# A change to a kernel

A Trainium2 kernel in raw Bass. Each change is traced through the code before it is run; then its result is given, and at the end why.

## The inputs

From the reference program:

~~~python
kernel_name = 'mk_flamingo_gated_d1_seqx_r8_4a3276'
~~~

The reference program's inputs, by name, type and shape:

~~~text
x: float32 [8, 128, 256]
ctx_2048: float32 [8, 128, 256]
g_xattn: float32 [1]
g_ffn: float32 [1]
L0_xattn_wq: float32 [256, 256]
L0_xattn_bq: float32 [256]
L0_xattn_wkv: float32 [512, 256]
L0_xattn_bkv: float32 [512]
L0_xattn_wp: float32 [256, 256]
L0_xattn_bp: float32 [256]
L0_ffn_gate_weight: float32 [64, 256]
L0_ffn_Wg: float32 [64, 176, 256]
L0_ffn_Wu: float32 [64, 176, 256]
L0_ffn_Wd: float32 [64, 256, 176]
L0_ffn_Sg: float32 [352, 256]
L0_ffn_Su: float32 [352, 256]
L0_ffn_Sd: float32 [256, 352]
~~~

## The kernel

This version passes the check below. Parts that the changes do not touch are left out, as marked.

~~~python
import concourse.bass as bass
from concourse import mybir
from contextlib import ExitStack
import numpy as np
P = 128
TILES, TOK, D = 8, 128, 256
T = TILES * TOK
HALF = T // 2
KC = D // P
HEADS, DH = 16, 16
VW = 32
ROWG = 4
HPC = HEADS // KC
EXPERTS, GROUPS, TOPG, TOPK = 64, 8, 3, 6
GSIZE = EXPERTS // GROUPS
CAP = 96
M = 176
MR = M - P
WG = 2 * M
ODD_AT = 64
MAINW = KC * WG + D
# ... lines 22 to 30 stand in the diff
NORM2 = ((0, 4), (4, 7), (7, 8))
H_BANK = (0, 1, 4, 5)
V_BANK = (4, 6, 7, 4)
UNIT_BUF = 4
ST_BANK = 2
Y_BANK = (7,) * (TILES - 2) + (5, 5)
RING = 8
# ... lines 38 to 46 stand in the diff
MARK, CHOSEN = 1.0, 2.0
SCALE = 1.0 / float(np.sqrt(DH))
def gated_block(nc, a, out):
    f32, bf16, u32 = mybir.dt.float32, mybir.dt.bfloat16, mybir.dt.uint32
    ALU, ACT, AX = mybir.AluOpType, mybir.ActivationFunctionType, mybir.AxisListType
    ctx = ExitStack()
    with ctx:
        def sb(name, shape, dt=f32):
            return ctx.enter_context(nc.sbuf_tensor(name, shape, dt))
        def sem(name):
            return ctx.enter_context(nc.semaphore(name))
# ... lines 58 to 64 stand in the diff
                at[0] += n
                return arena[0:parts, at[0] - n:at[0]]
            return cut
        stream = sb("stream", [P, 20 * T])
        cut = carver(stream)
        cut(20 * T - 10 * T)
        kEO = cut(KC * TILES * 2 * TOK).rearrange("p (c b j t) -> p c b j t", c=KC, b=TILES, j=2)
        qT = cut(KC * T).rearrange("p (c t) -> p c t", c=KC)
        probs = [cut(HEADS * TOK) for _ in range(2)]
        cut = carver(stream)
        wmain, wrem = [], []
        for _ in range(2):
            wmain += [cut(MAINW) for _ in range(RING)]
# ... lines 78 to 84 stand in the diff
        w_rows, w_fix = [cut(4 * D).rearrange("p (c h) -> p c h", c=4) for _ in range(2)]
        wkv = cut(KC * 2 * D).rearrange("p (k h) -> p k h", k=KC)
        vpad = cut(TILES * HEADS * VW).rearrange("p (b h e) -> p b h e", b=TILES, h=HEADS)
        headsT = [cut(4 * TOK) for _ in range(2)]
        cut = carver(scratch)
        sact = cut(3 * T)
        sgate = [cut(512) for _ in range(2)]
        key, key2 = [cut(HALF) for _ in range(2)]
        lists = cut(2 * EXPERTS, CAP)
        first, once = [cut(CAP, CAP) for _ in range(2)]
        slots = cut(EXPERTS, CAP)
        cut(T - 3 * EXPERTS - 2 * CAP)
        overT = cut(T, EXPERTS)
        logit, pexp, over = [cut(TILES * EXPERTS).rearrange("p (b e) -> p b e", b=TILES) for _ in range(3)]
        eout = cut(TILES * (EXPERTS + 8 - TOPK)).rearrange("p (b e) -> p b e", b=TILES)
        sup = [cut(512) for _ in range(2)]
        cut = carver(scratch)
        orow = [cut(D, CAP) for _ in range(OBUF)]
        gxT = [cut(KC * CAP).rearrange("p (k t) -> p k t", k=KC) for _ in range(2)]
# ... lines 104 to 116 stand in the diff
        wqT = sb("wqT", [P, KC, D])
        wpT = sb("wpT", [P, KC, D], bf16)
# ... lines 119 to 124 left out
        negmaxT = [sb(f"negmaxT{i}", [P, TOK], bf16) for i in range(2)]
        pick = sb("pick", [P, HEADS], bf16)
        kbias = sb("kbias", [P, KC, 2])
        rden = sb("rden", [P, 2, HEADS])
        ident = sb("ident", [P, P])
# ... lines 130 to 135 stand in the diff
        parity = slotc[:, 2 + EXPERTS:]
        tokv = xn[:, 0:4].rearrange("p b h -> p (b h)").rearrange("p (i t) -> p i t", i=2)
        zeros = sb("zeros", [P, 2 * ROW])
        stat = sb("stat", [P, TILES, 6])
        mv = sb("mv", [P, TILES, 2])
        veps = sb("veps", [P, TILES])
# ... lines 142 to 166 left out
        gout = sb("gout", [P, TILES, GROUPS + 8 - TOPG])
        gcap = sb("gcap", [P, TILES, GROUPS])
# ... lines 169 to 178 stand in the diff
        sgu = sb("sgu", [P, KC, 2, MS])
        sdn = sb("sdn", [P, 3, D])
        gw = [sb(f"gw{i}", [CAP, 1]) for i in range(4)]
        psum = ctx.enter_context(nc.psum_tensor("psum", [P, 8, 512], f32))
        bank = [psum[:, i] for i in range(8)]
        got_x, got_x2, got_w, got_w2, got_ctx, got_ctx2, got_kv, got_small, got_const, got_gate, got_tokv, got_shared, got_reverse = [
            sem(n) for n in ("got_x", "got_x2", "got_w", "got_w2", "got_ctx", "got_ctx2", "got_kv", "got_small", "got_const", "got_gate",
                             "got_tokv", "got_shared", "got_reverse")]
        got_main = [sem(f"got_main{r}") for r in range(2 * RING)]
# ... lines 188 to 198 stand in the diff
            sem(n) for n in ("mv_done", "bn_done", "bn2_done", "veps_done", "rstd_done", "nmr_done", "xn_done")]
        xq_done, xqT_psum, xqT_done = sem("xq_done"), sem("xqT_psum"), sem("xqT_done")
        w_done, w_psum, wT_done = sem("w_done"), sem("w_psum"), sem("wT_done")
        unit_psum, unit_done, odd_done, kbias_done = [sem(n) for n in ("unit_psum", "unit_done", "odd_done", "kbias_done")]
        v_psum, v_done = sem("v_psum"), sem("v_done")
        vpad_zero, headsT_done, heads_psum = sem("vpad_zero"), sem("headsT_done"), sem("heads_psum")
        s_psum, max_done, split_done, nm_psum, nm_done, st_psum, exp_done, pv_psum, norm_done, oq_done, att_chain, ors_done, round_done = [
            sem(n) for n in ("s_psum", "max_done", "split_done", "nm_psum", "nm_done", "st_psum", "exp_done",
                             "pv_psum", "norm_done", "oq_done", "att_chain", "ors_done", "round_done")]
        oT_psum, oT_done, y_psum, y1_done, x2_done = [
            sem(n) for n in ("oT_psum", "oT_done", "y_psum", "y1_done", "x2_done")]
        h_done, hT_psum, hT_done, logit_psum, shift_done, pexp_done = [
            sem(n) for n in ("h_done", "hT_psum", "hT_done", "logit_psum", "shift_done", "pexp_done")]
# ... lines 212 to 218 stand in the diff
        sg_psum, sgate_done, sact_done, sd_psum, base_done = [
            sem(n) for n in ("sg_psum", "sgate_done", "sact_done", "sd_psum", "base_done")]
# ... lines 221 to 229 stand in the diff
        def rem_slot(j):
            return j if j < PAIRS else PAIRS + j % PAIRS
        units = [("k", 0, 0), ("k", 1, 0), ("q", 0, 0), ("q", 1, 0), ("k", 0, 1), ("k", 1, 1), ("q", 0, 1), ("q", 1, 1)]
        token_rows = lambda t, n: t.rearrange("(a p) h -> p a h", p=P)[:, n]
        block = ctx.enter_context(nc.Block())
        @block.sync
        def _(sp):
            sp.dma_start(x[:, 0:4], a["x"][:, 0:4]).then_inc(got_x, 16)
            sp.dma_start(x[:, 4:8], a["x"][:, 4:8]).then_inc(got_x2, 16)
            sp.dma_start(w_rows[:, 0:2], a["w_rows"][:, 0:2]).then_inc(got_w, 16)
            sp.dma_start(wkv[:, :, 0:D], a["wkv"][:, :, 0:D]).then_inc(got_kv, 16)
            sp.dma_start(ctxT[:, :, 0:512], a["ctxT"][:, :, 0:512]).then_inc(got_ctx, 16)
            sp.dma_start(ctxT[:, :, 512:T], a["ctxT"][:, :, 512:T]).then_inc(got_ctx2, 16)
            sp.dma_start(w_rows[:, 2:4], a["w_rows"][:, 2:4]).then_inc(got_w2, 16)
            sp.dma_start(wkv[:, :, D:2 * D], a["wkv"][:, :, D:2 * D]).then_inc(got_w2, 16)
            sp.dma_start(gateT[:], a["gateT"]).then_inc(got_gate, 16)
            sp.dma_start(reverse[:], a["reverse"]).then_inc(got_reverse, 16)
            sp.wait_ge(pool_set, 1)
            sp.dma_start(table[T:ROWS].rearrange("(p a) h -> p (a h)", p=P), zeros[:]).then_inc(table_out, 16)
            sp.dma_start(sgu[:], a["sgu"]).then_inc(got_shared, 16)
            sp.dma_start(sdn[:, 0:2], a["sdn"][0:2 * P].rearrange("(c p) h -> p c h", p=P)).then_inc(got_shared, 16)
            sp.dma_start(sdn[0:SCH[2][1], 2], a["sdn"][2 * P:MS]).then_inc(got_shared, 16)
            def load(e, r):
                sp.dma_start(wmain[r], a["wmain"][e]).then_inc(got_main[r], 16)
            def load_rem(j, r):
                sp.dma_start(wrem[r], a["wrem"][j]).then_inc(got_rem[r], 16)
            for e in range(RING):
# ... lines 257 to 262 stand in the diff
            for e in range(RING, 2 * RING):
                load(e, e)
                if e % 2:
                    load_rem(e // 2, e // 2)
            for b in range(0, TILES, 2):
                sp.wait_ge(wrow_done, 1 + b // 4)
                for n in (b, b + 1):
                    sp.dma_start(table[P * n:P * n + P], rows[:, n]).then_inc(table_out, 16)
            with sp.Fori(0, LAPS) as lap:
                for r in range(RING):
                    if r % 2 == 0:
                        sp.wait_ge(down_psum, lap * PAIRS + (PAIRS + r // 2 + 1))
                        sp.nop(nofuse=True)
                    e = bass.ds(lap * RING + (2 * RING + r), 1)
                    load_from = a["wmain"][e].squeeze(0)
                    sp.dma_start(wmain[RING + r], load_from).then_inc(got_main[RING + r], 16)
# ... lines 279 to 295 stand in the diff
            g.memset(zeros[:], 0.0).then_inc(pool_set, 1)
            g.memset(vpad, 0.0).then_inc(vpad_zero, 1)
            pool.wait_ge(vpad_zero, 1)
            g.memset(vpad[:, :, :, DH:DH + 1], 1.0).then_inc(vpad_zero, 1)
            g.memset(neghalf[:], -0.5).then_inc(pool_set, 1)
            g.memset(onesb[:], 1.0).then_inc(pool_set, 1)
            g.memset(onesf[:], 1.0).then_inc(pool_set, 1)
            for i in range(2):
                g.memset(negmaxT[i][:], 0.0).then_inc(pool_set, 1)
            g.memset(gbest[:], MARK).then_inc(pool_set, 1)
            g.memset(gtop[:], MARK).then_inc(pool_set, 1)
            g.memset(cand[:], MARK).then_inc(pool_set, 1)
            g.memset(etop[:], MARK).then_inc(pool_set, 1)
            pool.wait_ge(veps_done, 1)
            pool.wait_ge(pool_set, 2)
            g.tensor_tensor(rstd[:], veps[:], neghalf[:], ALU.pow).then_inc(rstd_done, 1)
# ... lines 312 to 317 stand in the diff
                g.tensor_tensor(x[:, b], x[:, b], bvp[:, 1], ALU.add).then_inc(xp_done, 1)
            def residual(m):
                pool.wait_ge(y1_done, m + 1)
                g.tensor_tensor(x[:, m], xq[:, m], x[:, m], ALU.add).then_inc(x2_done, 1)
            def heads_to_int(b):
                pool.wait_ge(ors_done, b + 1)
                g.tensor_scalar(xn[:, b], xq[:, b], ors[:, b:b + 1], ROUND, ALU.mult, ALU.add).then_inc(round_done, 1)
                pool.wait_ge(round_done, b + 1)
                g.tensor_scalar(oq[:, b], xn[:, b], ROUND, None, ALU.subtract).then_inc(oq_done, 1)
            def norm2_rstd(i):
                n = slice(*NORM2[i])
# ... lines 329 to 331 left out
            for b in range(1, TILES):
                if b >= 3:
                    residual(b - 3)
# ... lines 335 to 347 stand in the diff
            residual(TILES - 1)
            norm2_rstd(2)
            def shared_hidden(u):
# ... lines 351 to 354 left out
                g.tensor_tensor(sact[0:n, c * T + 512 * h:c * T + 512 * h + 512], sgate[u % 2][0:n], sup[u % 2][0:n], ALU.mult).then_inc(sact_done, 1)
            for u in range(3):
                shared_hidden(u)
            for i, t in enumerate((first, once)):
# ... lines 359 to 384 stand in the diff
                    pool.wait_ge(gw_done, e + 1)
                    gather(e + GBUF)
# ... lines 387 to 389 left out
        def _(act):
            s = nc.scalar
            act.dma_start(bqk[:], a["bqk"]).then_inc(got_small, 16)
            act.dma_start(gates[:], a["gates"].broadcast_to([P, 2])).then_inc(got_small, 16)
            for i, t in enumerate((ident, before)):
                act.dma_start(t[:], a["consts"][:, P * i:P * i + P]).then_inc(got_const, 16)
            act.dma_start(slotc[:], a["consts"][:, 2 * P:]).then_inc(got_const, 16)
            for i in range(2):
                act.dma_start(bvp[:, i], a["bvp"][i:i + 1].broadcast_to([P, D])).then_inc(got_small, 16)
            def unit_out(u):
# ... lines 400 to 403 left out
                else:
                    s.activation(kEO[:, c, 4 * half:4 * half + 4, 0], bank[u % UNIT_BUF].rearrange("p (b t) -> p b t", b=4), ACT.Identity,
                                 bias=kbias[:, c, 0:1], scale=parity[:, 0:1]).then_inc(unit_done, 1)
            def normalise(b):
                s.activation(xn[:, b], x[:, b], ACT.Identity, bias=nmr[:, b:b + 1], scale=rstd[:, b:b + 1]).then_inc(xn_done, 1)
            def xq_across(j):
                act.wait_ge(xqT_psum, j + 1)
                s.activation(xqT[:, :, 256 * j:256 * j + 256], bank[6 + j % 2][:].rearrange("p (k t) -> p k t", k=KC), ACT.Copy).then_inc(xqT_done, 1)
# ... lines 412 to 422 left out
            s.activation(wqT[:].rearrange("p k (c o) -> p c k o", c=2), bank[4].rearrange("p (c k o) -> p c k o", c=2, k=KC), ACT.Copy).then_inc(wT_done, 1)
# ... lines 424 to 433 left out
            s.activation(wpT[:].rearrange("p k (c o) -> p c k o", c=2), bank[5][:, 0:256].bitcast(bf16).rearrange("p (c k o) -> p c k o", c=2, k=KC), ACT.Copy).then_inc(wT_done, 1)
            def negmax_across(b):
# ... lines 436 to 438 left out
                s.activation(negmaxT[b % 2][:], bank[7][:, 256:256 + TOK // 2].bitcast(bf16), ACT.Copy).then_inc(nm_done, 1)
            def heads_out(b):
# ... lines 441 to 443 left out
                s.activation(headsT[b % 2], bank[6], ACT.Copy).then_inc(headsT_done, 1)
            def heads_row(m):
                act.wait_ge(oT_psum, m + 1)
                s.activation(oT[m % 2][:], bank[6][:, 0:TOK].bitcast(bf16).rearrange("p (k t) -> p k t", k=KC), ACT.Copy).then_inc(oT_done, 1)
            def second_norm(b):
                s.activation(rows[:, b, 0:D], x[:, b], ACT.Identity, bias=nmr[:, b:b + 1], scale=rstd[:, b:b + 1]).then_inc(h_done, 1)
            def h_across(j):
                act.wait_ge(hT_psum, j + 1)
                s.activation(hT[:, :, 256 * j:256 * j + 256], bank[H_BANK[j]][:].rearrange("p (k t) -> p k t", k=KC), ACT.Copy).then_inc(hT_done, 1)
            def silu_gate(u):
                act.wait_ge(sg_psum, u + 1)
                if u >= 2:
                    act.wait_ge(sact_done, u - 1)
                n = SCH[u % 3][1]
                s.activation(sgate[u % 2][0:n], bank[2 * (u % 2)][0:n], ACT.Silu).then_inc(sgate_done, 1)
                s.activation(sup[u % 2][0:n], bank[2 * (u % 2) + 1][0:n], ACT.Copy).then_inc(sup_done, 1)
# ... lines 460 to 466 left out
            act.wait_ge(pool_set, 6)
# ... lines 468 to 498 left out
            h_across(3)
            exponentials(1)
# ... lines 501 to 508 stand in the diff
            for j in range(2):
                act.wait_ge(overT_psum, j + 1)
                s.activation(overT[:, 512 * j:512 * j + 512], bank[7][0:EXPERTS], ACT.Copy).then_inc(overT_done, 1)
# ... lines 512 to 515 left out
            def remainder(e, r):
                rows_at = ODD_AT * (r % 2)
                act.wait_ge(hidT_psum, e + 1)
# ... lines 519 to 527 stand in the diff
                if q:
                    remainder(j * 2 - 1, 2 * q - 1)
                silu_of(j * 2 + 1, 2 * q + 1)
                remainder(j * 2, 2 * q)
                if q:
                    rows_out(j - 1, q - 1, free)
# ... lines 534 to 540 left out
        def _(dve):
            v = nc.vector
            chain = [0]
            def link(ins):
                chain[0] += 1
                ins.then_inc(dve_chain, 1)
                dve.wait_ge(dve_chain, chain[0])
            def odd_out(u):
                what, c, half = units[u]
                dve.wait_ge(unit_done, u + 1)
                v.tensor_scalar(kEO[:, c, 4 * half:4 * half + 4, 1], bank[u % UNIT_BUF].rearrange("p (b t) -> p b t", b=4),
                                parity[:, 1:2], kbias[:, c, 1:2], ALU.mult, ALU.add).then_inc(odd_done, 1)
            def stats(b, done):
                v.bn_stats(stat[:, b], x[:, b]).then_inc(done, 1)
            def norm_scalars(done, base, meanwhile=lambda: None):
# ... lines 556 to 558 left out
                link(i)
                v.tensor_scalar(veps[:], mv[:, :, 1], EPS, None, ALU.add).then_inc(veps_done, 1)
                meanwhile()
                dve.wait_ge(rstd_done, base)
                v.scalar_tensor_tensor(out=nmr[:], in0=mv[:, :, 0], scalar=-1.0, in1=rstd[:], op0=ALU.mult, op1=ALU.mult).then_inc(nmr_done, 1)
            def fix_weights(i):
                link(v.tensor_reduce(wamax[:, i:i + 2], w_rows[:, i:i + 2], AX.X, ALU.max, apply_absolute_value=True))
                link(v.tensor_scalar(wsc[:, i:i + 2], wamax[:, i:i + 2], 1.0 / 127.0, 1e-8, ALU.mult, ALU.max))
                link(v.reciprocal(wrs[:, i:i + 2], wsc[:, i:i + 2]))
                for j in (i, i + 1):
                    last = v.tensor_scalar(w_fix[:, j], w_rows[:, j], wrs[:, j:j + 1], ROUND, ALU.mult, ALU.add)
                link(last)
            def wq_fixed():
                dve.wait_ge(got_w, 16)
                fix_weights(0)
                for i in range(2):
                    v.tensor_scalar(w_rows[:, i], w_fix[:, i], ROUND, wsc[:, i:i + 1], ALU.subtract, ALU.mult).then_inc(w_done, 1)
# ... lines 576 to 584 left out
            def quantise(half):
                for b in range(4 * half, 4 * half + 4):
                    i = v.tensor_scalar(xn[:, b], xn[:, b], qrs[:, b:b + 1], ROUND, ALU.mult, ALU.add)
                    if b % 2:
                        link(i)
                        for n in (b - 1, b):
                            v.tensor_scalar(xq[:, n], xn[:, n], ROUND, qsc[:, n:n + 1], ALU.subtract, ALU.mult).then_inc(xq_done, 1)
# ... lines 592 to 598 left out
            def values_of(j):
                dve.wait_ge(v_psum, j + 1)
                for b in (2 * j, 2 * j + 1):
                    v.tensor_tensor(vpad[:, b, :, 0:DH], bank[V_BANK[j]][:, D * (b % 2):D * (b % 2) + D].rearrange("p (h d) -> p h d", h=HEADS),
                                    bvp[:, 0].rearrange("p (h d) -> p h d", h=HEADS), ALU.add).then_inc(v_done, 1)
            dve.wait_ge(got_small, 64)
            dve.wait_ge(got_const, 48)
            v.tensor_tensor(kbias[:], bqk[:, 2:4].unsqueeze(2).broadcast_to([P, KC, 2]), parity.unsqueeze(1).broadcast_to([P, KC, 2]), ALU.mult).then_inc(kbias_done, 1)
            v.tensor_reduce(pick[:], ident[:].rearrange("p (i h) -> p h i", h=HEADS), AX.X, ALU.max).then_inc(consts_b, 1)
# ... lines 608 to 615 left out
            v.tensor_scalar(bvp[:, 1], bvp[:, 1], tg[:, 0:1], None, ALU.mult).then_inc(tbp_done, 1)
# ... lines 617 to 621 left out
            for i in range(2):
                v.tensor_scalar(wp_int[:, i], w_fix[:, 2 + i], ROUND, None, ALU.subtract).then_inc(w_done, 1)
                v.tensor_scalar(wdiag[:, i], ident[:], wsc[:, 2 + i:3 + i], None, ALU.mult).then_inc(w_done, 1)
# ... lines 625 to 627 left out
            def maximum(b, i):
                dve.wait_ge(s_psum, b + 1)
                v.tensor_reduce(rowmax[:, b % 2, HPC * i:HPC * (i + 1)].rearrange("p (r n) -> p r n", r=2),
                                psum[:, 2 * i:2 * i + 2].rearrange("p r (n m) -> p r n m", m=TOK), AX.X, ALU.max).then_inc(max_done, 1)
            def split_max(b):
# ... lines 633 to 635 left out
                v.tensor_scalar(negmax[:, u, :, 0:HEADS], four_times, -1.0, None, ALU.mult).then_inc(split_done, 1)
                dve.wait_ge(split_done, 2 * b + 1)
                v.scalar_tensor_tensor(out=negmax[:, u, :, HEADS:2 * HEADS], in0=four_times, scalar=-1.0, in1=negmax[:, u, :, 0:HEADS],
                                       op0=ALU.mult, op1=ALU.subtract).then_inc(split_done, 1)
# ... lines 640 to 642 left out
            def heads_normalised(b, u):
# ... lines 644 to 646 left out
                v.tensor_tensor(xq_flat[:, bass.ds(b * D, D)].rearrange("p (h d) -> p h d", h=HEADS), heads_out[:, :, 0:DH],
                                rden[:, u].unsqueeze(2).broadcast_to([P, HEADS, DH]), ALU.mult).then_inc(norm_done, 1)
            def heads_scale(b):
                one = bass.ds(b, 1)
                dve.wait_ge(norm_done, b + 1)
                v.tensor_reduce(oamax[:, one], xq_flat[:, bass.ds(b * D, D)], AX.X, ALU.max, apply_absolute_value=True).then_inc(att_chain, 1)
                dve.wait_ge(att_chain, STEPS * b + 2)
                v.tensor_scalar(osc[:, one], oamax[:, one], 1.0 / 127.0, 1e-8, ALU.mult, ALU.max).then_inc(att_chain, 1)
# ... lines 655 to 660 left out
            def project(m):
                dve.wait_ge(y_psum, m + 1)
                v.scalar_tensor_tensor(out=xq_flat[:, bass.ds(m * D, D)], in0=bank[Y_BANK[m]][:, 0:D], scalar=osc[:, bass.ds(m, 1)],
                                       in1=wscale[:], op0=ALU.mult, op1=ALU.mult).then_inc(y1_done, 1)
            def stats2(m):
                dve.wait_ge(x2_done, m + 1)
                v.bn_stats(stat_flat[:, bass.ds(m * 6, 6)], x_flat[:, bass.ds(m * D, D)]).then_inc(bn2_done, 1)
            def norm2_veps(i):
# ... lines 669 to 673 left out
                v.tensor_scalar(veps[:, n], mv[:, n, 1], EPS, None, ALU.add).then_inc(veps_done, 1)
            def norm2_nmr(i):
                n = slice(*NORM2[i])
                dve.wait_ge(rstd_done, 2 + i)
                v.scalar_tensor_tensor(out=nmr[:, n], in0=mv[:, n, 0], scalar=-1.0, in1=rstd[:, n], op0=ALU.mult, op1=ALU.mult).then_inc(nmr_done, 1)
# ... lines 679 to 703 left out
            def best_experts(half):
# ... lines 705 to 712 left out
                v.tensor_scalar(sel[:, n], eout[:, n, 0:EXPERTS], CHOSEN, None, ALU.is_equal).then_inc(sel_done, 1)
            def weights(half):
# ... lines 715 to 719 left out
                v.scalar_tensor_tensor(out=rows[:, n, D:ROW], in0=eout[:, n, 0:EXPERTS], scalar=CHOSEN, in1=pexp[:, n],
                                       op0=ALU.is_equal, op1=ALU.mult).then_inc(wrow_done, 1)
# ... lines 722 to 745 left out
            v.tensor_scalar(wscale[:], bank[5][:, 256:512], tg[:, 0:1], None, ALU.mult).then_inc(wT_done, 1)
# ... lines 747 to 756 left out
            v.tensor_scalar(xn[:, b], xq[:, b], ors[:, b:b + 1], ROUND, ALU.mult, ALU.add).then_inc(round_done, 1)
            dve.wait_ge(round_done, b + 1)
            v.tensor_scalar(oq[:, b], xn[:, b], ROUND, None, ALU.subtract).then_inc(oq_done, 1)
            dve.wait_ge(pool_set, 10)
# ... lines 761 to 775 left out
            best_groups(1)
            candidates(1)
# ... lines 778 to 786 stand in the diff
                if 8 * r + 8 < CAP:
                    link(v.match_replace(key, order[:, 8 * r:8 * r + 8], key, 0.0))
            def add_shared(j):
                dve.wait_ge(sd_psum, SD_ORDER.index(j) + 1)
                for b in (2 * j, 2 * j + 1):
                    v.scalar_tensor_tensor(out=x[:, b], in0=bank[SD_BANK[j]][:, D * (b % 2):D * (b % 2) + D], scalar=tg[:, 1:2],
                                           in1=x[:, b], op0=ALU.mult, op1=ALU.add).then_inc(base_done, 1)
# ... lines 794 to 796 left out
            v.scalar_tensor_tensor(out=over, in0=pos_bank, scalar=CAP - 1.0, in1=rows[:, :, D:ROW], op0=ALU.is_ge, op1=ALU.mult).then_inc(over_done, 1)
            for r in range(1, CAP // 8):
                round_(r)
# ... lines 800 to 806 stand in the diff
            v.tensor_copy(lists, bank[7][0:CAP, 0:2 * EXPERTS]).then_inc(lists_done, 1)
            dve.wait_ge(slot_psum, 1)
            choice, other = [bank[7][0:CAP, 256 + EXPERTS * i:256 + EXPERTS * (i + 1)] for i in range(2)]
# ... lines 810 to 820 stand in the diff
                dve.wait_ge(gT_psum, e + 1)
                v.tensor_copy(gxT[r % 2], bank[r % 2][:, 0:KC * CAP].rearrange("p (k t) -> p k t", k=KC)).then_inc(gxT_done, 1)
            def token_weights(e, r):
                v.tensor_scalar(gw[r % 4][:], gx[r % GBUF][:, bass.ds(e + D, 1)], slotc[0:CAP, 0:1], slotc[0:CAP, 1:2], ALU.mult, ALU.add).then_inc(gw_done, 1)
            def hidden(e, r):
                dve.wait_ge(silu_done, e + 1)
                dve.wait_ge(gw_done, e + 1)
                v.scalar_tensor_tensor(out=hid[r % 2], in0=silu[r % 2], scalar=gw[r % 4][:], in1=bank[2 + r % 2][0:CAP, M:2 * M],
                                       op0=ALU.mult, op1=ALU.mult).then_inc(hid_done, 1)
# ... lines 830 to 851 left out
            for j in range(FIRST):
                pair(j, j, True)
# ... lines 854 to 871 stand in the diff
            def unit(u):
                what, c, h = units[u]
# ... lines 874 to 887 left out
            def xq_across(j):
# ... lines 889 to 891 left out
                for k in range(KC):
                    for b in (2 * j, 2 * j + 1):
                        last = t.transpose(bank[6 + j % 2][:, 256 * k + P * (b % 2):256 * k + P * (b % 2) + P], xq[:, b, P * k:P * k + P], ident[:])
# ... lines 895 to 901 left out
            for c in range(2):
                for k in range(KC):
                    last = t.transpose(bank[4][:, 256 * c + P * k:256 * c + P * k + P], w_rows[:, c, P * k:P * k + P], ident[:])
# ... lines 905 to 979 left out
            def negmax_across(b):
# ... lines 981 to 983 left out
                t.transpose(bank[7][:, 256:256 + TOK // 2].bitcast(bf16), negmax[:, b % 2].rearrange("p r h -> p (r h)"), identb[:]).then_inc(nm_psum, 1)
# ... lines 985 to 1014 left out
            pe.wait_ge(pool_set, 4)
# ... lines 1016 to 1021 left out
            def h_across(j):
                pe.wait_ge(h_done, 2 * j + 2)
                for k in range(KC):
                    for b in (2 * j, 2 * j + 1):
                        last = t.transpose(bank[H_BANK[j]][:, 256 * k + P * (b % 2):256 * k + P * (b % 2) + P], rows[:, b, P * k:P * k + P], ident[:])
# ... lines 1027 to 1063 left out
            pe.wait_ge(y1_done, TILES)
            logits(2)
            h_across(3)
# ... lines 1067 to 1072 stand in the diff
                half = b // 4
                last = t.transpose(selT[EXPERTS * half:EXPERTS * (half + 1), P * (b % 4):P * (b % 4) + P], sel[:, b], identb[:])
            last.then_inc(selT_psum, 1)
            for b in range(TILES):
                dst = bank[6][:, EXPERTS * b:EXPERTS * b + EXPERTS]
                for c in range(b):
# ... lines 1079 to 1084 stand in the diff
                        last = t.matmul(bank[SD_BANK[j]][:, D * (b % 2):D * (b % 2) + D], sact[0:n, c * T + P * b:c * T + P * b + P], sdn[0:n, c], start=(c == 0), stop=(c == 2))
                last.then_inc(sd_psum, 1)
            shared_up(2, (1,))
            shared_up(3)
            shared_up(4)
            pe.wait_ge(over_done, 1)
# ... lines 1091 to 1104 stand in the diff
            t.transpose(bank[7][0:CAP, 0:2 * EXPERTS], order[:], ident[:]).then_inc(lists_psum, 1)
            pe.wait_ge(lists_done, 1)
# ... lines 1107 to 1109 left out
            for i, (w, src, w_last, src_last) in enumerate(((first, of_first, once, of_second), (reverse[:], of_second, once, of_first))):
# ... lines 1111 to 1114 left out
            pe.wait_ge(sact_done, 6)
            shared_down(3)
            shared_down(2)
            def rows_across(e, r, times):
                pe.wait_ge(got_rows[r % GBUF], times * 16 + 16 * (r // GBUF + 1))
                for k in range(KC):
                    last = t.transpose(bank[r % 2][:, CAP * k:CAP * k + CAP], gx[r % GBUF][:, P * k:P * k + P], ident[0:CAP, 0:CAP])
                last.then_inc(gT_psum, 1)
            def up(e, r, times):
                slot = main_slot(r)
                pe.wait_ge(got_main[slot], 16 if r < RING else times * 16 + 16 * (r // RING))
                pe.wait_ge(gxT_done, e + 1)
                for k in range(KC):
                    last = t.matmul(bank[2 + r % 2][0:CAP, 0:WG], gxT[r % 2][:, k], wgu[slot][:, k], start=(k == 0), stop=(k == KC - 1))
                last.then_inc(up_psum, 1)
            def hidden_across(e, r):
                rows_at = ODD_AT * (r % 2)
                pe.wait_ge(hid_done, e + 1)
                if r:
                    pe.wait_ge(hidT_done, e)
                    pe.wait_ge(hidR_done, e)
                t.transpose(bank[6][:, 0:CAP], hid[r % 2][:, 0:P], ident[0:CAP, 0:CAP])
                t.transpose(bank[7][0:rows_at + MR, CAP * (r % 2):CAP * (r % 2) + CAP], hid[r % 2][:, P - rows_at:M], ident[0:CAP, 0:CAP]).then_inc(hidT_psum, 1)
            def down(j, q, times):
                slot = rem_slot(q)
                pe.wait_ge(got_rem[slot], 16 if q < PAIRS else times * 16 + 16 * (q // PAIRS))
                pe.wait_ge(hidT_done, j * 2 + 2)
                pe.wait_ge(hidR_done, j * 2 + 2)
                if q:
                    pe.wait_ge(orow_done, j * 2)
                for i in range(2):
                    t.matmul(bank[4 + i][0:CAP, 0:D], hidT[(2 * q + i) % 4], wdn[main_slot(2 * q + i)], start=True, stop=False)
                for i in range(2):
                    rows_at = slice(ODD_AT * i, ODD_AT * i + MR)
                    last = t.matmul(bank[4 + i][0:CAP, 0:D], hidR[q % 2][rows_at], wrem[slot][rows_at], start=False, stop=True)
# ... lines 1150 to 1164 left out
            pe.wait_ge(base_done, TILES)
            for j in range(FIRST):
                pair(j, j, 0, True)
            for j in range(FIRST, EXPERTS // 2):
# ... lines 1169 to 1188 stand in the diff
def kernel(**inputs):
    import concourse.bacc as _bacc
    from concourse.bass_utils import run_bass_kernel_spmd as _run
    g = {k: np.asarray(v) for k, v in inputs.items()}
    n = lambda k: g["L0_" + k]
    lay = np.ascontiguousarray
    consts, tokv, reverse = constants()
    chunks = lambda t: lay(t.reshape(KC, P, -1).transpose(1, 0, 2))
    wg, wu = n("ffn_Wg"), n("ffn_Wu")
    wdn = n("ffn_Wd").transpose(0, 2, 1)
    wgu = np.concatenate([wg, wu], 1).reshape(EXPERTS, WG, KC, P).transpose(0, 3, 2, 1).reshape(EXPERTS, P, KC * WG)
    wrem = np.zeros((EXPERTS // 2, ODD_AT + MR, D), wdn.dtype)
    wrem[:, 0:MR], wrem[:, ODD_AT:] = wdn[0::2, P:], wdn[1::2, P:]
    arrays = {
        "x": lay(g["x"].transpose(1, 0, 2)),
        "ctxT": chunks(g["ctx_2048"].reshape(T, D).T),
        "wkv": chunks(n("xattn_wkv").T),
        "w_rows": lay(np.concatenate([n("xattn_wq").reshape(2, P, D), n("xattn_wp").reshape(2, P, D)]).transpose(1, 0, 2)),
        "bqk": lay(np.concatenate([n("xattn_bq").reshape(2, P), n("xattn_bkv")[:D].reshape(2, P)]).T),
        "bvp": np.stack([n("xattn_bkv")[D:], n("xattn_bp")]),
        "gates": np.concatenate([g["g_xattn"], g["g_ffn"]])[None],
        "consts": consts,
        "tokv": tokv,
        "reverse": reverse,
        "gateT": chunks(n("ffn_gate_weight").T),
        "wmain": lay(np.concatenate([wgu, wdn[:, 0:P]], 2)),
        "wrem": wrem,
        "sgu": lay(np.stack([n("ffn_Sg"), n("ffn_Su")]).reshape(2, MS, KC, P).transpose(3, 2, 0, 1)),
        "sdn": lay(n("ffn_Sd").T),
# ... lines 1218 to 1220 left out
    out = nc.dram_tensor("out", (TILES, TOK, D), mybir.dt.float32, kind="ExternalOutput").ap()
# ... lines 1222 to 1224 left out
~~~

## The check

Each version is built for the chip and then run in the instruction-level simulator with its race detector on. The run must end, and the outputs must be finite and agree with the reference within bounds. A version can fail by a data race, a semaphore race, a deadlock, NaN or inf, wrong values, a read of memory that it has not written, or a refusal by the build. The simulator fills memory that was never written with NaN and refuses most reads of bytes that still belong to an earlier tile. The race detector takes semaphore waits and drains, with what follows from them, as order. Queue order serves between TensorE's matmuls and transposes, except in the row-tile case below; on another engine it does not order a compute instruction's write after an earlier compute instruction's read, whatever the distance. It also counts as data races, when nothing orders them, two engines on one PSUM bank and 32-partition quadrant, reads included; two matmuls from different row tiles of one tiling mode into one bank and quadrant; and two Pool instructions in which different Q7 cores both read or both write the same 16 partitions, the cores being counted from each operand's start partition. A wait on an engine's compute instruction covers its earlier compute instructions. Most reads of SBUF or PSUM bytes last written under another tensor's name are refused, padding included.

## Change 1, to the kernel above

~~~diff
--- before.py
+++ after.py
@@ -22,9 +22,11 @@
 MS = 352
 SCH = [(0, 128), (128, 128), (256, 96)]
 ROW = D + EXPERTS
-SPARE = T
-LASTROW = T + CAP
 ROWS = T + 2 * P
+RANK = 16
+SUMMED = 4
+LASTROW = TOPK * T + P
+PARTS = TOPK * T + 2 * P
 LOGIT_BANK = (7, 6)
 SD_BANK = (4, 5, 6, 3)
 SD_ORDER = (1, 0, 3, 2)
@@ -38,9 +40,7 @@
 PAIRS = RING // 2
 GBUF = 8
 OBUF = 8
-ACCS = 3
 BEHIND = 3
-BASE = ACCS - 1
 EPS = 1e-5
 ROUND = 12582912.0
 LOWEST = -87.33
@@ -58,7 +58,7 @@
         def dram(name, shape, dt=f32):
             return nc.dram_tensor(name, shape, dt, kind="Internal").ap()
         table = dram("table", (ROWS, ROW))
-        acc = [dram(f"acc{i}", (ROWS, D)) for i in range(ACCS)]
+        parts = dram("parts", (PARTS, D))
         def carver(arena):
             at = [0]
             def cut(n, parts=P):
@@ -78,7 +78,8 @@
             wrem += [cut(D, ODD_AT + MR) for _ in range(PAIRS)]
         wgu = [w[:, 0:KC * WG].rearrange("p (k m) -> p k m", k=KC) for w in wmain]
         wdn = [w[:, KC * WG:] for w in wmain]
-        third_sum = cut(TILES * D).rearrange("p (b h) -> p b h", b=TILES)
+        cut = carver(stream)
+        ranked = [cut(TOPK * D) for _ in range(TILES)]
         scratch = sb("scratch", [P, 10880])
         cut = carver(scratch)
         xqT = cut(KC * T).rearrange("p (k t) -> p k t", k=KC)
@@ -104,13 +105,12 @@
         silu, hid = [[cut(M, CAP) for _ in range(2)] for _ in range(2)]
         hidT = [cut(CAP) for _ in range(4)]
         hidR = [cut(CAP, ODD_AT + MR) for _ in range(2)]
-        lastrow = cut((ACCS + 1) * D, EXPERTS).rearrange("p (i h) -> p i h", i=ACCS + 1)
+        lastrow = cut(D, EXPERTS)
         cut = carver(scratch[:, 7 * T:])
         gx = [cut(ROW, CAP) for _ in range(GBUF)]
         x = sb("x", [P, TILES, D])
         xn = sb("xn", [P, TILES, D])
         xq = sb("xq", [P, TILES, D])
-        sums = [xn, xq, third_sum]
         ctxT = sb("ctxT", [P, KC, T])
         hT = ctxT
         wp_int = sb("wp_int", [P, 2, D], bf16)
@@ -130,6 +130,7 @@
         identb = sb("identb", [P, P], bf16)
         before = sb("before", [P, P])
         beforeb = sb("beforeb", [P, P], bf16)
+        lowerb = sb("lowerb", [P, P], bf16)
         onesb = sb("onesb", [P, P], bf16)
         onesf = sb("onesf", [P, P])
         slotc = sb("slotc", [P, 2 + EXPERTS + 2])
@@ -169,10 +170,10 @@
         cand = sb("cand", [P, TILES, EXPERTS + 8 - TOPK])
         etop = sb("etop", [P, TILES, 8])
         sel = sb("sel", [P, TILES, EXPERTS], bf16)
+        selS = sb("selS", [P, HALF], bf16)
         last = sb("last", [P, 4])
         order = sb("order", [2 * EXPERTS, CAP])
         reverse = sb("reverse", [CAP, CAP])
-        slotv = sb("slotv", [CAP, 2, EXPERTS])
         empty = sb("empty", [CAP, EXPERTS])
         gidx = sb("gidx", [CAP, EXPERTS], u32)
         sidx = sb("sidx", [CAP, EXPERTS], u32)
@@ -188,11 +189,12 @@
         got_rem = [sem(f"got_rem{r}") for r in range(2 * PAIRS)]
         got_rows = [sem(f"got_rows{i}") for i in range(GBUF)]
         table_out = sem("table_out")
-        acc_in = [sem(f"acc_in{i}") for i in range(ACCS)]
+        parts_zero = sem("parts_zero")
+        out_done = [sem(f"out_done{i}") for i in range(OBUF)]
         got_last = sem("got_last")
-        got_acc = [sem(f"got_acc{i}") for i in range(4)]
+        got_ranked = [sem(f"got_ranked{b}") for b in range(TILES)]
         stored = sem("stored")
-        pool_set, dve_chain, act_chain, pool_chain = sem("pool_set"), sem("dve_chain"), sem("act_chain"), sem("pool_chain")
+        pool_set, dve_chain = sem("pool_set"), sem("dve_chain")
         tanh_done, tbp_done, xp_done = sem("tanh_done"), sem("tbp_done"), sem("xp_done")
         consts_b = sem("consts_b")
         mv_done, bn_done, bn2_done, veps_done, rstd_done, nmr_done, xn_done = [
@@ -212,7 +214,7 @@
         wrow_done, sel_done, selT_psum, key_done, pos_psum, over_done, overT_psum, overT_done = [
             sem(n) for n in ("wrow_done", "sel_done", "selT_psum", "key_done", "pos_psum", "over_done",
                              "overT_psum", "overT_done")]
-        selS_done, key_made = sem("selS_done"), sem("key_made")
+        selS_done, rank_psum, key_made = sem("selS_done"), sem("rank_psum"), sem("key_made")
         slotc_done, lists_done, lists_psum = sem("slotc_done"), sem("lists_done"), sem("lists_psum")
         order_done, slot_psum, idx_done = sem("order_done"), sem("slot_psum"), sem("idx_done")
         sup_done = sem("sup_done")
@@ -221,9 +223,8 @@
         gT_psum, gxT_done, up_psum, silu_done, hid_done, hidT_psum, hidT_done, down_psum, gw_done, orow_done, sidx_done = [
             sem(n) for n in ("gT_psum", "gxT_done", "up_psum", "silu_done", "hid_done", "hidT_psum", "hidT_done", "down_psum",
                              "gw_done", "orow_done", "sidx_done")]
-        hidR_done, landed = sem("hidR_done"), sem("landed")
-        last_done, corr_psum, sum_done, y_done = [sem(n) for n in ("last_done", "corr_psum", "sum_done", "y_done")]
-        FILL = 2 * 16
+        hidR_done = sem("hidR_done")
+        corr_psum, sum_done, y_done = [sem(n) for n in ("corr_psum", "sum_done", "y_done")]
         FIRST, LAPS = PAIRS + 1, EXPERTS // RING - 2
         def main_slot(e):
             return e if e < RING else RING + e % RING
@@ -257,6 +258,8 @@
                 load(e, e)
                 if e % 2:
                     load_rem(e // 2, e // 2)
+            sp.dma_start(parts[0:TOPK * T].rearrange("(p a b) h -> p a (b h)", p=P, b=2),
+                         zeros[:, 0:2 * D].unsqueeze(1).broadcast_to([P, TOPK * T // P // 2, 2 * D])).then_inc(parts_zero, 16)
             sp.wait_ge(oq_done, TILES)
             sp.dma_start(tokv, a["tokv"]).then_inc(got_tokv, 16)
             sp.wait_ge(pv_psum, TILES)
@@ -279,17 +282,15 @@
                     if r % 2:
                         j = bass.ds(lap * PAIRS + (2 * PAIRS + r // 2), 1)
                         sp.dma_start(wrem[PAIRS + r // 2], a["wrem"][j].squeeze(0)).then_inc(got_rem[PAIRS + r // 2], 16)
-            for i in range(ACCS):
-                sp.wait_ge(acc_in[i], FILL + 16 * len(range(i, EXPERTS, ACCS)))
-            for i in range(ACCS):
-                sp.dma_start(lastrow[:, i], acc[i][LASTROW:LASTROW + EXPERTS]).then_inc(got_last, 16)
-            for j in range(4):
-                for i, t in enumerate(sums):
-                    sp.dma_start(t[:, 2 * j:2 * j + 2], token_rows(acc[i][0:T], slice(2 * j, 2 * j + 2))).then_inc(got_acc[j], 16)
-            for j in range(4):
-                sp.wait_ge(y_done, j + 1)
-                sp.dma_start(out[2 * j:2 * j + 2].rearrange("b p h -> p b h"), xn[:, 2 * j:2 * j + 2]).then_inc(stored, 16)
-            sp.wait_ge(stored, 64)
+            for i in range(OBUF):
+                sp.wait_ge(out_done[i], 16 * (EXPERTS // OBUF))
+            sp.dma_start(lastrow, parts[LASTROW:LASTROW + EXPERTS]).then_inc(got_last, 16)
+            for b in range(TILES):
+                sp.dma_start(ranked[b], parts[TOPK * TOK * b:TOPK * TOK * (b + 1)].rearrange("(p k) h -> p (k h)", k=TOPK)).then_inc(got_ranked[b], 16)
+            for b in range(TILES):
+                sp.wait_ge(y_done, b + 1)
+                sp.dma_start(out[b], xn[:, b]).then_inc(stored, 16)
+            sp.wait_ge(stored, 16 * TILES)
         @block.gpsimd
         def _(pool):
             g = nc.gpsimd
@@ -312,6 +313,9 @@
             pool.wait_ge(got_const, 48)
             g.tensor_copy(identb[:], ident[:]).then_inc(consts_b, 1)
             g.tensor_copy(beforeb[:], before[:]).then_inc(consts_b, 1)
+            g.tensor_copy(lowerb[:], before[:]).then_inc(pool_set, 1)
+            pool.wait_ge(pool_set, 11)
+            g.memset(lowerb[0:EXPERTS, EXPERTS:P], 0.0).then_inc(pool_set, 1)
             pool.wait_ge(tbp_done, 1)
             for b in range(TILES):
                 pool.wait_ge(xn_done, b + 1)
@@ -335,13 +339,6 @@
                 if b == TILES - 1:
                     norm2_rstd(0)
                 heads_to_int(b - 1)
-            pool.wait_ge(pool_set, 1)
-            for i in range(ACCS):
-                if i != BASE:
-                    g.dma_start(acc[i][0:T].rearrange("(p a) h -> p a h", p=P),
-                                zeros[:, 0:D].unsqueeze(1).broadcast_to([P, TILES, D])).then_inc(acc_in[i], 16)
-            for i in range(ACCS):
-                g.dma_start(acc[i][T:ROWS].rearrange("(p a) h -> p (a h)", p=P), zeros[:, 0:2 * D]).then_inc(acc_in[i], 16)
             residual(TILES - 3)
             residual(TILES - 2)
             norm2_rstd(1)
@@ -359,26 +356,19 @@
                 g.tensor_tensor(t, ident[0:CAP, 0:CAP], slotc[0:CAP, i:i + 1].broadcast_to([CAP, CAP]), ALU.mult).then_inc(slotc_done, 1)
             pool.wait_ge(got_tokv, 16)
             pool.wait_ge(selS_done, 1)
-            g.tensor_tensor(key2, key2, tokv[:, 1], ALU.mult).then_inc(key_done, 1)
+            g.tensor_tensor(key2, selS[:], tokv[:, 1], ALU.mult).then_inc(key_done, 1)
             for u in range(3, 6):
                 shared_hidden(u)
             def gather(e):
                 g.indirect_dma_start(gx[e % GBUF], None, table, bass.IndirectOffsetOnAxis(gidx[:, e:e + 1], 0)).then_inc(got_rows[e % GBUF], 16)
             def scatter(e):
                 pool.wait_ge(orow_done, e + 1)
-                pool.wait_ge(acc_in[e % ACCS], FILL + 16 * (e // ACCS))
-                if e >= ACCS:
-                    pool.sem_inc(landed, 1)
-                g.indirect_dma_start(acc[e % ACCS], bass.IndirectOffsetOnAxis(sidx[:, e:e + 1], 0), orow[e % OBUF], None,
-                                     compute_op=ALU.add).then_inc(acc_in[e % ACCS], 16)
+                g.indirect_dma_start(parts, bass.IndirectOffsetOnAxis(sidx[:, e:e + 1], 0), orow[e % OBUF], None).then_inc(out_done[e % OBUF], 16)
             pool.wait_ge(table_out, 16 * (TILES + 1))
             pool.wait_ge(idx_done, 1)
             for e in range(GBUF):
                 gather(e)
-                if e == 4:
-                    pool.wait_ge(base_done, TILES)
-                    pool.wait_ge(acc_in[BASE], 16)
-                    g.dma_start(token_rows(acc[BASE][0:T], slice(0, TILES)), x[:]).then_inc(acc_in[BASE], 16)
+            pool.wait_ge(parts_zero, 16)
             pool.wait_ge(sidx_done, 1)
             for e in range(EXPERTS + BEHIND):
                 if e + GBUF < EXPERTS:
@@ -501,8 +491,7 @@
             silu_gate(0)
             silu_gate(1)
             act.wait_ge(selT_psum, 1)
-            act.wait_ge(key_made, 1)
-            s.activation(key2, bank[4][:, 0:HALF // 2].bitcast(bf16), ACT.Copy).then_inc(selS_done, 1)
+            s.activation(selS[:], bank[4][:, 0:HALF // 2].bitcast(bf16), ACT.Copy).then_inc(selS_done, 1)
             silu_gate(2)
             silu_gate(3)
             silu_gate(4)
@@ -519,9 +508,9 @@
                 s.activation(hidR[r // 2 % 2][rows_at:rows_at + MR], bank[7][rows_at:rows_at + MR, CAP * (r % 2):CAP * (r % 2) + CAP], ACT.Copy).then_inc(hidR_done, 1)
             def rows_out(j, q, free):
                 act.wait_ge(down_psum, j + 1)
-                if free:
-                    act.wait_ge(landed, j * 2 + 2 - OBUF)
                 for i in range(2):
+                    if free:
+                        act.wait_ge(out_done[(2 * q + i) % OBUF], 16 * ((2 * q + i) // OBUF))
                     s.activation(orow[(2 * q + i) % OBUF], bank[4 + i][0:CAP, 0:D], ACT.Copy).then_inc(orow_done, 1)
             def pair(j, q, free):
                 silu_of(j * 2, 2 * q)
@@ -778,9 +767,9 @@
             best_experts(1)
             weights(1)
             pos_bank = bank[6][:].rearrange("p (b e) -> p b e", b=TILES)
-            dve.wait_ge(selT_psum, 1)
-            dve.wait_ge(got_tokv, 16)
-            v.tensor_tensor(key, bank[4][:, 0:HALF // 2].bitcast(bf16), tokv[:, 0], ALU.mult).then_inc(key_made, 1)
+            dve.wait_ge(rank_psum, 1)
+            dve.wait_ge(selS_done, 1)
+            v.tensor_tensor(key, bank[5], selS[:], ALU.mult).then_inc(key_made, 1)
             dve.wait_ge(key_made, 1)
             def round_(r):
                 link(v.max(order[:, 8 * r:8 * r + 8], key))
@@ -800,7 +789,7 @@
                 if r == 4:
                     dve.wait_ge(key_done, 1)
                     link(v.tensor_reduce(last[:, 0:1], key2, AX.X, ALU.max))
-                    link(v.tensor_scalar(last[:, 1:2], last[:, 0:1], -1.0, T + 1.0, ALU.mult, ALU.add))
+                    link(v.tensor_scalar(last[:, 1:2], last[:, 0:1], -float(RANK), RANK * (T + 1.0), ALU.mult, ALU.add))
                     link(v.scalar_tensor_tensor(out=last[:, 2:3], in0=last[:, 0:1], scalar=0.0, in1=last[:, 1:2], op0=ALU.is_gt, op1=ALU.mult))
             v.tensor_copy(order[:, CAP - 1:CAP], last[:, 2:3]).then_inc(order_done, 1)
             dve.wait_ge(lists_psum, 1)
@@ -810,11 +799,10 @@
             link(v.tensor_copy(slots, choice))
             link(v.scalar_tensor_tensor(out=empty[:], in0=slots, scalar=0.0, in1=other, op0=ALU.is_equal, op1=ALU.mult))
             link(v.tensor_tensor(slots, slots, empty[:], ALU.add))
-            v.tensor_scalar(gidx[:], slots, -1.0, float(T), ALU.mult, ALU.add).then_inc(idx_done, 1)
-            link(v.tensor_scalar(slotv[:, 1], slots, slotc[0:CAP, 0:1], None, ALU.mult))
-            link(v.scalar_tensor_tensor(out=empty[:], in0=slotv[:, 1], scalar=0.0, in1=slotc[0:CAP, 2:2 + EXPERTS], op0=ALU.is_equal, op1=ALU.mult))
-            link(v.tensor_scalar(slotv[:, 0], slotv[:, 1], -1.0, float(T), ALU.mult, ALU.add))
-            v.tensor_tensor(sidx[:], slotv[:, 0], empty[:], ALU.add).then_inc(sidx_done, 1)
+            v.tensor_scalar(gidx[:], slots, -1.0 / RANK, T + 0.4, ALU.mult, ALU.add).then_inc(idx_done, 1)
+            dve.wait_ge(idx_done, 1)
+            link(v.scalar_tensor_tensor(out=empty[:], in0=gidx[:], scalar=float(RANK + TOPK), in1=slots, op0=ALU.mult, op1=ALU.add))
+            v.scalar_tensor_tensor(out=sidx[:], in0=empty[:], scalar=slotc[0:CAP, 0:1], in1=slotc[0:CAP, 2:2 + EXPERTS], op0=ALU.mult, op1=ALU.add).then_inc(sidx_done, 1)
             for j in SD_ORDER[:3]:
                 add_shared(j)
             def rows_across(e, r):
@@ -854,18 +842,12 @@
             for j in range(FIRST, EXPERTS // 2):
                 pair(j, j, j + 1 < EXPERTS // 2)
             hidden_across(EXPERTS - 1, EXPERTS - 1)
-            dve.wait_ge(got_last, 16 * ACCS)
-            for i in range(1, ACCS):
-                v.tensor_tensor(lastrow[:, ACCS], lastrow[:, ACCS if i > 1 else 0], lastrow[:, i], ALU.add).then_inc(last_done, 1)
-                dve.wait_ge(last_done, i)
-            for j in range(4):
-                dve.wait_ge(got_acc[j], 16 * ACCS)
-                two = xn[:, 2 * j:2 * j + 2]
-                for i in range(1, ACCS):
-                    v.tensor_tensor(two, two, sums[i][:, 2 * j:2 * j + 2], ALU.add).then_inc(sum_done, 1)
-                    dve.wait_ge(sum_done, (ACCS - 1) * j + i)
-                dve.wait_ge(corr_psum, j + 1)
-                v.tensor_tensor(two, two, bank[j][:].rearrange("p (b h) -> p b h", b=2), ALU.add).then_inc(y_done, 1)
+            for b in range(TILES):
+                dve.wait_ge(got_ranked[b], 16)
+                v.tensor_reduce(xn[:, b], ranked[b][:, 0:SUMMED * D].rearrange("p (k h) -> p h k", k=SUMMED), AX.X, ALU.add).then_inc(sum_done, 1)
+                dve.wait_ge(sum_done, b + 1)
+                dve.wait_ge(corr_psum, b + 1)
+                v.tensor_tensor(xn[:, b], xn[:, b], bank[b][:, 0:D], ALU.add).then_inc(y_done, 1)
         @block.tensor
         def _(pe):
             t = nc.tensor
@@ -1067,6 +1049,8 @@
             logits(3)
             shared_up(1)
             shared_up(2, (0,))
+            pe.wait_ge(got_tokv, 16)
+            t.matmul(bank[5][:], ident[:], tokv[:, 0], start=True, stop=False)
             pe.wait_ge(sel_done, 2)
             selT = bank[4][:, 0:HALF // 2].bitcast(bf16)
             for b in range(TILES):
@@ -1079,6 +1063,9 @@
                     t.matmul(dst, onesb[:], sel[:, c], start=(c == 0), stop=False)
                 last = t.matmul(dst, beforeb[:], sel[:, b], start=(b == 0), stop=True)
             last.then_inc(pos_psum, 1)
+            pe.wait_ge(selS_done, 1)
+            pe.wait_ge(pool_set, 12)
+            t.matmul(bank[5][:], lowerb[:], selS[:], start=False, stop=True).then_inc(rank_psum, 1)
             def shared_down(j):
                 for b in (2 * j, 2 * j + 1):
                     for c, (m0, n) in enumerate(SCH):
@@ -1091,14 +1078,13 @@
             for j in range(2):
                 if j:
                     pe.wait_ge(sact_done, 3)
+                    pe.wait_ge(key_made, 1)
                     shared_down(1)
                     pe.wait_ge(overT_done, j)
                 for b in range(4):
                     last = t.transpose(bank[7][0:EXPERTS, P * b:P * b + P], over[:, 4 * j + b], ident[:])
                 last.then_inc(overT_psum, 1)
             shared_up(5)
-            pe.wait_ge(key_made, 1)
-            pe.wait_ge(selS_done, 1)
             shared_down(0)
             pe.wait_ge(order_done, 1)
             pe.wait_ge(overT_done, 2)
@@ -1169,20 +1155,25 @@
                 pair(j, j, 0, j + 1 < EXPERTS // 2)
             hidden_across(EXPERTS - 1, EXPERTS - 1)
             down(EXPERTS // 2 - 1, EXPERTS // 2 - 1, 0)
-            pe.wait_ge(last_done, ACCS - 1)
-            for j in range(4):
-                for b in (2 * j, 2 * j + 1):
-                    last = t.matmul(bank[j][:, D * (b % 2):D * (b % 2) + D], overT[:, P * b:P * b + P], lastrow[:, ACCS], start=True, stop=True)
+            pe.wait_ge(orow_done, EXPERTS)
+            pe.wait_ge(got_last, 16)
+            for b in range(TILES):
+                t.matmul(bank[b][:, 0:D], overT[:, P * b:P * b + P], lastrow, start=True, stop=False)
+                t.matmul(bank[b][:, 0:D], ident[:], x[:, b], start=False, stop=False)
+            for b in range(TILES):
+                pe.wait_ge(got_ranked[b], 16)
+                for k in range(SUMMED, TOPK):
+                    last = t.matmul(bank[b][:, 0:D], ident[:], ranked[b][:, D * k:D * k + D], start=False, stop=(k == TOPK - 1))
                 last.then_inc(corr_psum, 1)
 def constants():
     slot = np.arange(P)
     notlast = np.where(slot == CAP - 1, 0.0, 1.0)
-    spare = np.repeat(slot[:, None].astype(np.float64), EXPERTS, 1)
-    spare[CAP - 1] = CAP + np.arange(EXPERTS)
+    spare = np.full((P, EXPERTS), -float(RANK * T))
+    spare[CAP - 1] = LASTROW + np.arange(EXPERTS)
     odd = (slot // DH % 2).astype(np.float64)
     c = np.concatenate([np.eye(P), np.triu(np.ones((P, P)), 1), notlast[:, None], 1 - notlast[:, None], spare, 1 - odd[:, None], odd[:, None]], 1)
     tok = np.arange(T).reshape(2, 1, HALF)
-    tokv = np.repeat(np.stack([T - tok, tok + 1], 2), EXPERTS, 1).reshape(P, 2, HALF)
+    tokv = np.repeat(np.stack([RANK * (T - tok), tok + 1], 2), EXPERTS, 1).reshape(P, 2, HALF)
     reverse = np.zeros((CAP, CAP))
     reverse[:CAP - 1, :CAP - 1] = np.eye(CAP - 1)[::-1]
     return c.astype(np.float32), tokv.astype(np.float32), reverse.astype(np.float32)
~~~

### Trace

1. The diff, in order.
   - Constants: `RANK=16`, `SUMMED=4`, `LASTROW=6T+128`, `PARTS=6T+256`.
   - Three `acc` tables become one DRAM `parts`.
   - `ranked` tiles are cut from `stream`, `lastrow` shrinks, `lowerb` and `selS` are new.
   - Semaphores `parts_zero`, `out_done[8]`, `got_ranked[8]`, `rank_psum` are new.
   - SP zeroes `parts` and later loads `lastrow` and `ranked`.
   - Pool builds `lowerb`, takes key2 from `selS`, scatters without accumulation, and loses the block at `e == 4`.
   - ACT copies `selS` and waits on `out_done`.
   - DVE changes key, index and final sums. PE adds a rank matmul in bank 5 and the final sums in banks 0 to 7.

2. Index arithmetic. A chosen token gives the key 16(T−tok)+rank, with rank 0 to 5. `gidx` = tok − rank/16 + 0.4, which lies between tok+0.0875 and tok+0.4. It becomes tok by truncation or by rounding. `sidx` = slots + 22·tok − 16T = 6·tok + rank. An empty slot gives gidx T and sidx 22T − 16T = 6T = 6144. Slot 95 gives 6272+e, at most 6335, below PARTS = 6400. The values fit.

3. Rank matmul. `lowerb` is the strict triangle with [0:64, 64:128] zeroed, so each token half counts its own lower experts. The memset waits `pool_set` 11, and PE waits 12. Setters before it: zeros, neghalf, onesb, onesf, two negmaxT and four MARK fills make 10, so the copy is 11 and the memset 12. Bank 5 is opened by `ident` × `tokv[:, 0]` after `got_tokv`, and closed after `selS_done`. `shared_down(1)` writes bank 5 only after `key_made` 1, which closes the reuse.

4. Could key and `selS` meet in bank 4? ACT alone reads `selT` in bank 4 now. `shared_down(1)` uses SD_BANK[1]=5. `shared_down(0)` uses bank 4, and PE has waited `selS_done`. Closed.

5. `ranked` space: 8·1536 = 12288 columns of `stream`, over wmain 0 to 11 and wrem 0 to 3. SP loads them after every `out_done[i]` reaches 16·8 = 128. Each scatter waits `orow_done`, which follows `down_psum`, so all weight reads are over.

6. ACT reuse of `orow`: expert 8 waits `out_done[0]` ≥ 16, expert 63 waits `out_done[7]` ≥ 112. Only one scatter is in flight per semaphore, since the next on that slot needs the ACT copy. Inside a loop the `q` passed decides the value. The hidden pair loop supplies it, and the printed calls use q=j.

7. Final sums. Bank b gets `overT`·`lastrow`, x, then ranks 4 and 5, all 128 partitions. The start matmul clears the bank once. `orow_done` 64 covers ACT's reads of banks 4 and 5. x was finished under `base_done` 8, which PE waited. DVE adds the sum of ranks 0 to 3 after `corr_psum` b+1. No value is missing.

8. The removed Pool block: `if e == 4: pool.wait_ge(base_done, TILES)`, then the acc wait and DMA. What did that wait cover besides x? The gathers 5, 6 and 7 came after it. Their targets are in `scratch[:, 7*T:]`, from column 7168, 320 columns each: gx[4] 8448–8768, gx[5] 8768–9088, gx[6] 9088–9408, gx[7] 9408–9728.

9. The second carve of `scratch`: sact 0–3072, sgate to 4096, keys to 5120, lists to 5248, first and once to 5440, slots to 5504, a gap of 640 to 6144, overT to 7168. Then logit, pexp and over reach 8704, and eout (8·66 = 528) reaches 9232. sup[0] is 9232–9744 and sup[1] 9744–10256. So gx[6] shares 9232–9408 with sup[0], and gx[7] lies wholly in it.

10. Who reads sup[0] last? Pool, in `shared_hidden(4)`: `g.tensor_tensor(sact..., sgate[u % 2][0:n], sup[u % 2][0:n], ALU.mult).then_inc(sact_done, 1)`, with u=4, n=128. Its completion is `sact_done` 5. The gathers write partitions 0–95 of those columns. A wait reached through `sact_done` ≥ 5 is needed between them.

11. The waits now before gather(6): `table_out` 144 and `idx_done` 1. `table_out` comes from SP after `wrow_done`, before any of this. `idx_done` follows `slot_psum` on DVE. PE before the slot matmuls waits `sact_done` 3, `key_made`, `overT_done`, `order_done` and `lists_done`. `pe.wait_ge(sact_done, 6)` stands after the slot loop.

12. Could the ACT path give it? `silu_gate(5)` waits `sact_done` 4, that is u ≤ 3, and writes sup[1]. Nothing later refills sup[0]. The key2 product (`key_done`) stands before `shared_hidden(3)`. The add_shared calls that would carry `sact_done` 6 follow `sidx_done` in the printed code: `for j in SD_ORDER[:3]`. The few lines left out around the slot matmuls cannot be read. The printed later wait for 6 suggests none there.

13. Does Pool's own order help? The gather is a DMA fed from the Pool queue. The Trainium skill's GPSIMD reference says the cores start the next Pool instruction on finishing their own share, and it asks for a wait on the producer's semaphore between two such instructions. The check likewise gives no order to a write after an earlier compute instruction's read on that engine. Here the read of `shared_hidden(4)` and the gather's write have no wait between them. `base_done` 8 used to carry `sact_done` 6 via `sd_psum`, and it is gone ahead of gathers 6 and 7.

14. A second place: row 6T of `parts`. Every expert under 96 tokens sends its empty slots there, and scatters e and e+1 use different `out_done` semaphores with no wait between. Formerly `acc_in` ordered them. The row is never read, so values stand, but the writes overlap unordered. The skill's DMA page says nothing orders DMAs across engines. Whether the detector follows indirect rows is not printed.

15. Weighing: the arithmetic holds, no wait forms a cycle, and the build has no evident objection. The gx[6]/gx[7] writes over sup[0], freed from the `base_done` wait, are unordered on every schedule, with row 6T behind them. The forecast is a data race.

Verdict before the run: it fails with a data race (chance of passing: 14 in 100).

### Result

The version failed with a data race.

~~~text
RaceCondition: Single-core race (core 0)
WRITE(scratch) without proper synchronization with prior op READ(scratch) which is Pool instruction #63, but this WRITE is only synchronized with Pool instructions through #62. The current op is SDMA packets on SWDGE queue 0 (qPoolDynamic) engines 0,1,2,3,4,5,6,7,8,9,10,11,12,13,14,15 (#6 on engine 0).
Prior Instruction I-361 :  PL TensorTensor wait:S[sup_done]>=5 out=[dt.float32@scratch_set+1536:[[10880, 128], [1, 512]]] in=[dt.float32@scratch_set+3072:[[10880, 128], [1, 512]], dt.float32@scratch_set+9232:[[10880, 128], [1, 512]]] op=AluOpType.mult  update:S[sact_done]++1
Current Instruction I-387 :  PL DMACopy out=[dt.float32@scratch_set+9088:[[10880, 96], [1, 320]]] in=[dt.float32@table_set:[[320, 1280], [1, 320]], dt.uint32@gidx_set+6:[[64, 96], [1, 1]], R[Pool_last_index_385]] queue=qPoolDynamic mode=Copy oob_is_err=True cce_op=AluOpType.bypass single_packet=False ant_dge_precooked=False  update:S[got_rows6]+=16
Prior Instruction Traceback:
  File 
~~~

## Trying a fix

Steps 8 to 14 of the trace found it, step 13 decisively: I-361 is `shared_hidden(4)` reading `sup[0]` at column 9232; I-387 is `gather(6)` writing 9088 to 9407. Pool needs a completion wait there; waiting `sact_done` 6 covers gathers 6 and 7.

~~~diff
--- before.py
+++ after.py
@@ -368,4 +368,6 @@
             pool.wait_ge(idx_done, 1)
             for e in range(GBUF):
+                if e == 6:
+                    pool.wait_ge(sact_done, 6)
                 gather(e)
             pool.wait_ge(parts_zero, 16)
~~~

All six products are issued by Pool before the gathers, so the wait cannot form a cycle, and six is the final count. Both gathers over `sup[0]` then follow its last read. The removed table copy stays removed. The main risk is step 14: empty slots of different scatters write row 6144 of `parts` without order, and the detector may track those rows once this first fault is gone. Chance of passing: 72 in 100.

The patched version failed with a data race.

~~~text
RaceCondition: Single-core race (core 0)
WRITE(parts) without proper synchronization with prior op WRITE(parts) that updates out_done4 to 16, but this WRITE only waited on out_done4 >= 0. Both are SDMA packets (numbered per (queue, engine) ring, over the whole run, in the order their producers registered them): prior is packets on SWDGE queue 0 (qPoolDynamic) engines 6,7,8 (#20 on engine 0); current is packets on SWDGE queue 0 (qPoolDynamic) engines 7,8,9 (#26 on engine 0): the two DMAs spray these bytes over their engines differently (or the simulator does not know which engine moves which byte of one of them, as for a DMA transpose [cut]
[cut]
~~~

### A second try, on top of the first

The run shows the first fault gone; step 14's hidden fault now appears. Two Pool-queue writes of `parts` overlap; the later waited only for `out_done4` ≥ 0, and engines 6,7,8 and 7,8,9 carry them. The message is cut and names no row. Chosen tokens have distinct rows 6·tok + rank and slot 95 has `LASTROW` + e, but every empty slot gives 22T − 16T = 6144, so likely that row collides. The uniform `spare` set this off; formerly `acc_in` also ordered scatters. Repair must supply either order or disjoint rows. Disjoint rows keep the scatters independent and also mend repeats inside one DMA: row 6T + 64·slot + e for each empty slot, with `LASTROW` moved to 6T + 64·95 so that slot 95 continues the pattern.

~~~diff
--- before.py
+++ after.py
@@ -26,6 +26,6 @@
 RANK = 16
 SUMMED = 4
-LASTROW = TOPK * T + P
-PARTS = TOPK * T + 2 * P
+LASTROW = TOPK * T + EXPERTS * (CAP - 1)
+PARTS = TOPK * T + EXPERTS * CAP
 LOGIT_BANK = (7, 6)
 SD_BANK = (4, 5, 6, 3)
@@ -805,5 +805,8 @@
             dve.wait_ge(idx_done, 1)
             link(v.scalar_tensor_tensor(out=empty[:], in0=gidx[:], scalar=float(RANK + TOPK), in1=slots, op0=ALU.mult, op1=ALU.add))
-            v.scalar_tensor_tensor(out=sidx[:], in0=empty[:], scalar=slotc[0:CAP, 0:1], in1=slotc[0:CAP, 2:2 + EXPERTS], op0=ALU.mult, op1=ALU.add).then_inc(sidx_done, 1)
+            link(v.tensor_scalar(empty[:], empty[:], slotc[0:CAP, 0:1], -float(RANK * T), ALU.mult, ALU.add))
+            link(v.tensor_scalar(slots, slots, slotc[0:CAP, 0:1], None, ALU.mult))
+            link(v.scalar_tensor_tensor(out=slots, in0=slots, scalar=0.0, in1=slotc[0:CAP, 2:2 + EXPERTS], op0=ALU.is_equal, op1=ALU.mult))
+            v.tensor_tensor(sidx[:], empty[:], slots, ALU.add).then_inc(sidx_done, 1)
             for j in SD_ORDER[:3]:
                 add_shared(j)
@@ -1171,6 +1174,6 @@
     slot = np.arange(P)
     notlast = np.where(slot == CAP - 1, 0.0, 1.0)
-    spare = np.full((P, EXPERTS), -float(RANK * T))
-    spare[CAP - 1] = LASTROW + np.arange(EXPERTS)
+    spare = EXPERTS * slot[:, None].astype(np.float64) + np.arange(EXPERTS)
+    spare[CAP - 1] += (RANK + TOPK) * T
     odd = (slot // DH % 2).astype(np.float64)
     c = np.concatenate([np.eye(P), np.triu(np.ones((P, P)), 1), notlast[:, None], 1 - notlast[:, None], spare, 1 - odd[:, None], odd[:, None]], 1)
~~~

A chosen slot keeps 6·tok + rank. An empty one gets 6T + 64·slot + e, at most 6T + 6079, and slot 95 gets −16T + 6080 + e + 22T = `LASTROW` + e, inside `PARTS` = 12288. All values are exact in fp32. The in-place steps use `link`, after `idx_done`. No two scattered rows coincide, so no order is needed. What remains is an unseen fault later, in the final sums or the `orow` reuse. Chance of passing: 82 in 100.

The patched version passed the check.

The run confirms both repairs together; the patched version was not run on a chip. The first was tested alone only up to the second fault, and the second's hunks were tested only together. They cure both faults. Gathers 6 and 7 give up overlap with `shared_hidden(5)`, although `sact_done` 5 would cover `sup[0]`. `parts` grows from 6400 to 12288 rows. The first cause's "Steps 8 to 14" should end at 13; step 14 concerns `parts`.

## Why change 1 failed

The deciding rule is the stated check: queue order outside TensorE does not order a DMA's write after an earlier compute instruction's read. Before the change, `pool.wait_ge(base_done, TILES)` protected gathers 5 to 7, since `base_done` 8 implied every `sd_psum`, and so PE's `pe.wait_ge(sact_done, 6)`.

The second fault has its own rule. A DMA's write is not ordered after an earlier DMA's write, in one ring or across engines, unless a wait or an explicit drain that shows the earlier DMA complete lies between them. Before the change, neighbouring scatters went to different `acc` tables, and a scatter to the same table waited for `acc_in`. Each empty slot below 95 also had its own row within a scatter.

Whether a chip could be harmed by the first fault, with cores still multiplying reading gathered rows as `sup` and spoiling `sact`, is not shown. How often the wait for `idx_done` would hide this is not run. The second spoils no value, since the shared row is never read.

The trace in hindsight. Steps 8 to 13 decided the first fault. Step 12 leaned on left-out lines around the slot matmuls, and the first message settles that doubt for this pair.

Step 14 foresaw the second fault and left open whether the detector follows indirect rows. Its sentence that `acc_in` formerly ordered scatters e and e+1 is false: they used different `acc_in` semaphores, and what kept them apart was their different `acc` tables. The second try's words on `acc_in` do not hold for neighbouring scatters. The run after the first try reports two unordered writes of `parts`. That message names no row, but giving each empty slot its own row removed the race. The patched version passed, so steps 2 to 7 met no further fault there.

To carry over. When a change drops a DMA and the waits in front of it, list what each wait covered for the instructions after it. Then compare the column ranges of aliased buffers, such as gather targets over a scratch tile that the issuing Pool engine itself still reads. When scatters lose the waits or the separate tables that kept them apart, check that their rows are disjoint or that a wait orders them, dummy rows that nothing reads included.
